# A change to a kernel

A Trainium2 kernel in raw Bass. Each change is traced through the code before it is run; then its result is given, and at the end why.

## The inputs

From the reference program:

~~~python
kernel_name = 'mk_xattn_seq_d1_seqx_r4_1eb0af'
~~~

The reference program's inputs, by name, type and shape:

~~~text
x: float32 [16, 128, 320]
ctx_768: float32 [16, 128, 192]
L0_xattn_Wq: float32 [320, 320]
L0_xattn_Wk: float32 [192, 320]
L0_xattn_Wv: float32 [192, 320]
L0_xattn_Wq_ca: float32 [4, 320]
L0_xattn_Wk_ca: float32 [192, 320]
L0_xattn_Wv_ca: float32 [192, 320]
L0_xattn_Wout: float32 [320, 320]
L0_xattn_b_out: float32 [320]
~~~

## The kernel

This version passes the check below. Parts that the changes do not touch are left out, as marked.

~~~python
from contextlib import ExitStack
import concourse.bass as bass
from concourse import mybir
F32 = mybir.dt.float32
F32R = mybir.dt.float32r
BF16 = mybir.dt.bfloat16
U32 = mybir.dt.uint32
ACT = mybir.ActivationFunctionType
ALU = mybir.AluOpType
AX = mybir.AxisListType
B, S, HID = 16, 128, 320
CAD, T = 192, 4
HEADS = 8
D = HID // HEADS
SCALE = float(D) ** -0.5
KEYS = S - T
PAIRS = B // 2
KC = 3 * D
NC = 3
# ... lines 20 to 26 left out
CP = 2
# ... lines 28 to 30 left out
KL = QW - QC
# ... lines 32 to 36 left out
BIAS_ROW = 96
X_SPLIT = 1 + XC
CTX_SPLIT = 1 + CP
P3_PART = [0, 0, 1, 1]
VW_PART = [0, 1, 0, 1]
class At:
    def __init__(self, j, a, b, kind):
        self.j, self.a, self.b, self.kind = j, a, b, kind
        self.par = b % 2
    def lin(self, per, off=0):
        if self.a == 0:
            return per * self.b + off
        return self.j * (per * self.a) + (per * self.b + off)
    def half(self, per, off=0):
        if self.a == 0:
            return per * (self.b // 2) + off
        return self.j * per + (per * (self.b // 2) + off)
    def next(self):
        return At(self.j, self.a, self.b + 1, "next")
class Ring:
    def __init__(self, prologue, first, mid, last, epilogue):
        self.lists = dict(prologue=prologue, first=first, mid=mid, last=last, epilogue=epilogue)
    def no(self, at, name):
        n = {k: len(v) for k, v in self.lists.items()}
        if at == "prologue":
            k = self.lists["prologue"].index(name)
            return k, k % 2
        if at == "epilogue":
            k = n["prologue"] + n["first"] + (PAIRS - 2) * n["mid"] + n["last"]
            k += self.lists["epilogue"].index(name)
            return k, k % 2
        k = self.lists[at.kind].index(name)
        if at.kind == "first":
            k += n["prologue"]
            return k, k % 2
        k += n["prologue"] + n["first"] - n["mid"]
        return at.lin(n["mid"], k), (n["mid"] * at.b + k) % 2
    def ago(self, at, name):
        if at.kind == "first":
            return self.no("prologue", name)
# ... lines 77 to 80 left out
LATE_D = [["v2T"], ["VW0", "VW1"], ["VW2", "VW3"], ["CA1"]]
def of_a(end, front):
    return end * ["P3T"] + front * ["QM", "MT", "XG", "QT01", "V0", "V1"]
def of_d(late, end, front):
    return (end * ["hsT0"] + ["PV0"] + late * LATE_D[0] + end * ["out0"]
            + front * ["KT2"] + late * LATE_D[1] + end * ["out1"] + ["PV1"]
            + front * ["KT01"] + late * LATE_D[2] + front * ["MsT"] + ["PV2"]
            + late * LATE_D[3] + ["PV3"])
RING_A = Ring(["QM", "MT", "k2T", "QT01", "G0", "V0", "G2", "V1", "XG"],
              of_a(0, 1), of_a(1, 1), of_a(1, 0), ["P3T"])
RING_D = Ring(["CA0", "MsT", "G1", "KT2", "KT01"],
              of_d(1, 0, 1), of_d(0, 1, 1), of_d(0, 1, 0), ["out0", "out1"])
def attention(nc, x, x_cols, x_heads, ctx_cols, ca_cols, ca_picked, Wq, WqT, Wk, Wv, Wq_ca, Wk_ca,
              Wv_ca, Wout, Wout_heads, masks_in, out):
    with ExitStack() as stack:
# ... lines 96 to 99 left out
        def sem(name):
            return stack.enter_context(nc.semaphore(name))
# ... lines 102 to 116 left out
        masks = sb("masks", [128, 2, NC, HEADS, T])
# ... lines 118 to 123 left out
        ca_rows = sb("ca_rows", [128, B, S], BF16)
        ca_now = sb("ca_now", [128, 2, 4, S], BF16)
# ... lines 126 to 140 left out
        k_blocks = sb("k_blocks", [KC, 2, 3, 2, KEYS])
        k_last = sb("k_last", [KL, 2, 2, 2, KEYS])
# ... lines 143 to 146 left out
        m_stack = sb("m_stack", [S, 2, HEADS, 32], BF16)
        m_rows = sb("m_rows", [128, 2, 2, S], BF16)
        neg_max = sb("neg_max", [S, HEADS])
        max_rest = sb("max_rest", [S, HEADS])
        probs = sb("probs", [S, HEADS, S])
        sums = sb("sums", [S, 2, HEADS])
        recip = sb("recip", [S, 2, HEADS])
        probsT = sb("probsT", [S, HEADS, S])
        hs = sb("hs", [S, 2, XC * XP])
        xg = sb("xg", [S, 2, HEADS, XW])
        by_tile = sb("by_tile", [S, 2, 2 * S])
        hsT_r = [sb(f"hsT_r{i}", [XP, 2, XC, S], F32R) for i in range(2)]
        by_head = sb("by_head", [S, 2, HEADS, HD])
        scores3 = sb("scores3", [S, 2, HT])
        max3 = sb("max3", [S, 2 * HEADS])
        less3 = sb("less3", [S, 2 * HEADS, T])
        exp3 = sb("exp3", [S, 2 * HEADS, T])
        sum3 = sb("sum3", [S, 2, 2 * HEADS])
# ... lines 165 to 169 left out
        turned = [ps("turned0"), ps("turned1")]
# ... lines 171 to 193 left out
        ctx_split = sem("ctx_split")
        x_split = sem("x_split")
        hs_twice = sem("hs_twice")
# ... lines 197 to 206 left out
        d_filled = sem("d_filled")
        d_drained = sem("d_drained")
        scored = sem("scored")
        maxed = sem("maxed")
        max_split = sem("max_split")
        stack_turned = sem("stack_turned")
        placed = sem("placed")
# ... lines 214 to 219 stand in the diff
        inverted = sem("inverted")
        scores3_made = sem("scores3_made")
        max3_made = sem("max3_made")
        less3_made = sem("less3_made")
        exp3_made = sem("exp3_made")
        sum3_made = sem("sum3_made")
# ... lines 226 to 238 left out
        def pairs(engine, body):
            body(At(0, 0, 0, "first"))
            with engine.Fori(0, (PAIRS - 2) // 2) as j:
                body(At(j, 2, 1, "mid"))
                body(At(j, 2, 2, "mid"))
            body(At(0, 0, PAIRS - 1, "last"))
        def unit(at, k):
            return at.lin(4, k)
        @block.sync
        def _(sp):
            def load_x(row, par):
                sp.dma_start(x_sb[:, par], x[bass.ds(row, 2)].rearrange("b s h -> s b h")) \
                    .then_inc(loaded_x[par], 16)
            def load_xT(pair):
                sp.dma_start(xT[:].rearrange("p c n -> p (c n)"),
                             x_cols[bass.ds(pair, 1)].rearrange("o p n -> (o p) n")) \
                    .then_inc(loaded_xT, 16)
            def load_ctx(pair):
                sp.dma_start(ctxT[:].rearrange("p c n -> p (c n)"),
                             ctx_cols[bass.ds(pair, 1)].rearrange("o p n -> (o p) n")) \
                    .then_inc(loaded_ctx, 16)
            def load_xh(pair):
                sp.dma_start(x_h[:].rearrange("p c n -> p (c n)"),
                             x_heads[bass.ds(pair, 1)].rearrange("o p n -> (o p) n")) \
                    .then_inc(loaded_xh, 16)
            def store(b, row):
                sp.dma_start(out[bass.ds(row, 1)].rearrange("b s h -> (b s) h"), out_sb[:, b, :]) \
# ... lines 266 to 281 left out
            sp.wait_ge(ctx_split, CTX_SPLIT)
            load_ctx(1)
            sp.wait_ge(a_filled, RING_A.no("prologue", "XG")[0] + 1)
# ... lines 285 to 287 left out
            def body(at):
                more, ahead = at.kind != "last", at.a != 0 or at.b + 2 < PAIRS
                first = at.kind == "first"
                if not first:
                    before = [fixed(at.lin(2, b - 2)) for b in range(2)]
                    out_made = [fixed(RING_D.no(at, f"out{b}")[0] + 1) for b in range(2)]
                    if more:
                        row = fixed(at.lin(2, 2))
                if more and ahead:
                    pair = fixed(at.lin(1, 2))
                    x_done = fixed(at.lin(X_SPLIT, 2 * X_SPLIT))
                    ctx_done = fixed(at.lin(CTX_SPLIT, 2 * CTX_SPLIT))
                    xg_made = fixed(RING_A.no(at, "XG")[0] + 1)
                if not first:
                    for b in range(2):
                        sp.wait_ge(d_drained, out_made[b])
                        store(b, before[b])
                    if more:
                        load_x(row, 1 - at.par)
                if more and ahead:
                    sp.wait_ge(x_split, x_done)
                    load_xT(pair)
                    sp.wait_ge(ctx_split, ctx_done)
# ... lines 311 to 313 left out
            body(At(0, 0, 0, "first"))
            sp.wait_ge(d_drained, RING_D.no(At(0, 0, 0, "first"), "VW3")[0] + 1)
# ... lines 316 to 321 left out
            with sp.Fori(0, (PAIRS - 2) // 2 - 1) as j:
                body(At(j, 2, 1, "mid"))
                body(At(j, 2, 2, "mid"))
            body(At(0, 0, PAIRS - 3, "mid"))
            body(At(0, 0, PAIRS - 2, "mid"))
            body(At(0, 0, PAIRS - 1, "last"))
            for b in range(2):
                sp.wait_ge(d_drained, RING_D.no("epilogue", f"out{b}")[0] + 1)
# ... lines 330 to 333 left out
        def _(pool):
            gp = nc.gpsimd
            gp.memset(ident[:], 0.0).then_inc(made, 1)
            pool.wait_ge(made, 1)
            gp.affine_select(out=ident[:], in_=ident[:], compare_op=ALU.not_equal, fill=1.0, base=0,
                             pattern=[[-1, 128]], channel_multiplier=1).then_inc(made, 1)
            pool.wait_ge(made, 2)
            gp.tensor_copy(ident16[:], ident[:]).then_inc(made, 1)
            gp.memset(m_stack[:, :, :, MAX_COL:], 0.0).then_inc(made, 1)
            pool.wait_ge(made, 4)
            gp.memset(m_stack[:, :, 0:4, MAX_COL:MAX_COL + 3], 1.0).then_inc(made, 1)
            gp.memset(m_stack[:, :, 4:8, MAX_COL + 3:MAX_COL + 6], 1.0).then_inc(made, 1)
            gp.memset(wk[:, :, HID:QW], 0.0).then_inc(zeroed, 1)
            gp.memset(zeros[:], 0.0).then_inc(zeroed, 1)
            gp.memset(xg[:, :, :, HD:HD + 1], 1.0)
            gp.memset(xg[:, :, :, HD + 1:], 0.0).then_inc(made, 1)
            pool.wait_ge(loaded_caT, 16)
            by_token = caT[:].rearrange("c r (b t) -> c r b t", t=T)
            for r in range(2):
                gp.tensor_tensor(ca_diff[:, r].rearrange("c (b t) -> c b t", t=TD),
# ... lines 354 to 356 left out
            for b in range(2):
                gp.memset(out_sb[:, b, 0:2], 0.0).then_inc(out_free[b], 16)
            def split(src, rest, parts, base, done):
                gp.tensor_tensor(parts[:, 0, :], src, zeros[:, 0:2 * HT], ALU.add).then_inc(done, 1)
                pool.wait_ge(done, base + 1)
                gp.tensor_tensor(rest[:, :], src, parts[:, 0, :], ALU.subtract).then_inc(done, 1)
                pool.wait_ge(done, base + 2)
                gp.tensor_tensor(parts[:, 1, :], rest[:, :], zeros[:, 0:2 * HT], ALU.add) \
                    .then_inc(done, 1)
                pool.wait_ge(done, base + 3)
            def low_inputs(at):
                for src, parts, per, done in ((xT, xT_r, X_SPLIT, x_split),
                                              (ctxT, ctxT_r, CTX_SPLIT, ctx_split)):
                    pool.wait_ge(done, at.lin(per, per + 1))
                    for c in range(per - 1):
                        gp.tensor_tensor(parts[1][:, c, :], src[:, c, :], parts[0][:, c, :],
                                         ALU.subtract).then_inc(done, 1)
            def stack_m(at):
                base = at.lin(9, 9)
                pool.wait_ge(a_drained, RING_A.no(at, "MT")[0] + 1)
                split(m[:, :], m_rest, m_parts, base, m_step)
                for slot, part in sorted(enumerate(M_PART), key=lambda sp: -sp[1]):
# ... lines 379 to 381 left out
                    if part == 2:
                        less = m_parts[:, 1, :].rearrange("k (bh t) -> k bh t", t=T)
                        gp.tensor_tensor(dst, src, less, ALU.subtract).then_inc(m_step, 1)
                    else:
                        gp.tensor_copy(dst, src).then_inc(m_step, 1)
            def low_weight(w, parts, full, n):
                pool.wait_ge(w_high, n)
                gp.tensor_tensor(parts[:, full + 1:], w[:, 0:full], parts[:, 0:full], ALU.subtract) \
                    .then_inc(w_parts, 1)
                pool.wait_ge(w_parts, 2 * n - 1)
                gp.tensor_tensor(parts[64:XP, full], w[64:XP, full], parts[64:XP, full],
                                 ALU.subtract).then_inc(w_parts, 1)
                pool.wait_ge(w_parts, 2 * n)
# ... lines 395 to 400 stand in the diff
            def body(at):
                if at.kind != "last":
                    low_inputs(at)
                if at.kind != "first":
# ... lines 405 to 410 stand in the diff
                if at.kind == "last":
                    pool.wait_ge(d_drained, RING_D.no(at, "PV3")[0] + 1)
                    twice(1)
            pairs(pool, body)
        @block.scalar
        def _(act):
            def copy(dst, src, scale=1.0):
                return nc.scalar.activation(dst, src, ACT.Copy, scale=scale)
            def piece(at, name):
                n, bank = RING_A.no(at, name)
# ... lines 421 to 428 left out
            copy(xT_r[0][:], xT[:]).then_inc(x_split, 1)
            act.wait_ge(loaded_ctx, 16)
            copy(ctxT_r[0][:], ctxT[:]).then_inc(ctx_split, 1)
            def high_weight(w, parts, full):
                copy(parts[:, 0:full + 1], w[:]).then_inc(w_high, 1)
# ... lines 434 to 436 left out
            def setup(name):
# ... lines 438 to 445 left out
                else:
                    ins = g_out(copy, src, int(name[1]))
                ins.then_inc(a_drained, 1)
            def front(at, name):
                par = 0 if at == "prologue" else 1 - at.par
                src = piece(at, name)
                if name == "MT":
                    ins = copy(m[:, :].rearrange("k (b n) -> k b n", b=2),
                               src[:, 0:2 * KL].rearrange("k (b n) -> k b n", b=2)[:, :, HID - QC:KL])
                elif name == "XG":
                    ins = copy(xg[:, :, :, 0:HD], src[:, 0:2 * HEADS * HD]
                               .rearrange("k (b h n) -> k b h n", b=2, h=HEADS))
                elif name == "QT01":
                    ins = copy(qT[:, par, 0:2, :], src[0:KC, :].rearrange("p (c n) -> p c n", c=2),
                               SCALE)
                elif name == "QM":
                    ins = copy(qT[0:KL, par, 2, :], src[0:KL, 0:2 * S], SCALE)
                ins.then_inc(a_drained, 1)
            def values(src, par, b):
                copy(v_sb[0:KEYS, par, b, :], src[0:KEYS, 0:HID]).then_inc(a_drained, 1)
# ... lines 466 to 469 left out
            def high_x(at):
                act.wait_ge(a_filled, RING_A.ago(at, "QT01")[0] + 1)
                act.wait_ge(loaded_xT, at.lin(16, 32))
                copy(xT_r[0][:], xT[:]).then_inc(x_split, 1)
            def high_ctx(at):
                act.wait_ge(a_filled, RING_A.ago(at, "V1")[0] + 1)
                act.wait_ge(loaded_ctx, at.lin(16, 32))
                copy(ctxT_r[0][:], ctxT[:]).then_inc(ctx_split, 1)
            def high_hidden(at, b):
                if b == 0:
                    n, bank = RING_D.no(at, "hsT0")
                    act.wait_ge(d_filled, n + 1)
# ... lines 482 to 485 left out
                copy(hsT_r[0][:, b], src[:, 0:XC * S].rearrange("p (c n) -> p c n", c=XC)) \
                    .then_inc(hs_high, 1)
            def exps_turned(n):
                for half in range(2):
                    act.wait_ge(turned_full, n * 2 + (half + 1))
                    nc.scalar.activation(probsT[:, 4 * half:4 * half + 4, :],
                                         turned[half].rearrange("k (h q) -> k h q", h=4), ACT.Exp) \
                        .then_inc(exped, 1)
# ... lines 494 to 502 left out
            front("prologue", "QM")
            act.wait_ge(loaded_wv, 16)
            high_weight(wv, wv_r, CP - 1)
            front("prologue", "MT")
            setup("k2T")
            front("prologue", "QT01")
# ... lines 509 to 512 left out
            front("prologue", "XG")
# ... lines 514 to 516 left out
                act.wait_ge(less3_made, at.lin(1, 1))
                nc.scalar.activation(exp3[:], less3[:], ACT.Exp, scale=SCALE).then_inc(exp3_made, 1)
            def copy_probs3(at):
                src = piece(at, "P3T")
                copy(probs3T[:, :, :], src[:, 0:2 * S].rearrange("p (b n) -> p b n", b=2)) \
                    .then_inc(a_drained, 1)
            def copy_tiles(at, k):
# ... lines 524 to 529 stand in the diff
                    high_x(at)
# ... lines 531 to 545 stand in the diff
                if more:
                    front(at, "QM")
                    front(at, "MT")
# ... lines 549 to 554 stand in the diff
                    front(at, "QT01")
            pairs(act, body)
            for b in range(2):
                act.wait_ge(last_turned, b + 1)
                copy(hsT_r[0][:, b], scores[b][:, 0:XC * S].rearrange("p (c n) -> p c n", c=XC)) \
                    .then_inc(hs_high, 1)
            copy_probs3("epilogue")
        @block.vector
        def _(dve):
            v = nc.vector
            def copy(dst, src):
                return v.tensor_copy(dst, src)
            def piece(at, name):
                n, bank = RING_D.no(at, name)
                dve.wait_ge(d_filled, n + 1)
# ... lines 570 to 574 left out
            v.memset(ca_now[:].bitcast(U32), 0)
# ... lines 576 to 578 left out
            v.tensor_tensor(wq[:, :, HID:QW].rearrange("p c (h t) -> p c h t", h=HEADS),
                            wca_t[:].unsqueeze(2).broadcast_to([XP, XC, HEADS, T]),
# ... lines 581 to 583 left out
            copy(wq_r[:, 0:XC], wq[:]).then_inc(wq_split, 1)
# ... lines 585 to 603 left out
                    wide = [t.rearrange("q (b t) -> q b t", t=T).unsqueeze(2)
                            .broadcast_to([S, B, 4, T])
                            for t in (ca_parts[:, 0, :], ca_parts[:, 1, :], ca_rest[:, :])]
                    if part == 2:
                        v.tensor_tensor(dst, wide[2], wide[1], ALU.subtract).then_inc(ca_split, 1)
                    else:
                        v.tensor_copy(dst, wide[part]).then_inc(ca_split, 1)
# ... lines 611 to 620 stand in the diff
                    if name == "v2T":
                        for c in range(NC):
                            rows = KC if c < NC - 1 else BIAS_ROW
                            ins = v.tensor_tensor(
                                v2_blocks[0:rows, c].rearrange("p b (h t) -> p b h t", h=HEADS),
                                src[0:rows, c * B * T:(c + 1) * B * T]
                                    .rearrange("p (b t) -> p b t", b=B)
                                    .unsqueeze(2).broadcast_to([rows, B, HEADS, T]),
                                hmask[0:rows, c].unsqueeze(1).broadcast_to([rows, B, HEADS, T]),
                                ALU.mult)
                    elif name == "CA1":
                        ins = ca_rows_out(src, 1)
                    else:
                        n = int(name[2])
                        copy(vw_parts[0][:, n, :], src[:, 0:HID]).then_inc(vw_high, 1)
# ... lines 636 to 638 left out
                    ins.then_inc(d_drained, 1)
            def front(at, name):
                par = 0 if at == "prologue" else 1 - at.par
                src = piece(at, name)
                if name == "KT01":
                    for j in range(3):
                        for c in range(2):
                            ins = v.tensor_scalar(
                                k_blocks[:, c, j],
                                src[0:KC, c * 2 * KEYS:(c + 1) * 2 * KEYS]
                                    .rearrange("p (b k) -> p b k", b=2),
                                hmask[:, 0, j, 0:1], None, ALU.mult)
                elif name == "KT2":
                    for j in range(2):
                        ins = v.tensor_scalar(
                            k_last[:, par, j],
                            src[0:KL, 0:2 * KEYS].rearrange("p (b k) -> p b k", b=2),
                            hmask[0:KL, 0, j, 0:1], None, ALU.mult)
                else:
                    ins = copy(m_rows[:, :, :, :],
                               src[:, 0:2 * S].bitcast(BF16)
                                   .rearrange("p (b g n) -> p b g n", b=2, g=2))
                ins.then_inc(d_drained, 1)
            def maxima(n, keys):
                for half in range(2):
                    dve.wait_ge(scored, n * 2 + (half + 1))
# ... lines 665 to 667 left out
            def split_max(at, b):
                done, base = at.lin(8, 4 * b), at.lin(2, b)
                part = ca_stack[:, bass.ds(base, 1), :, MAX_COL:MAX_COL + 6] \
# ... lines 671 to 674 left out
                copy(part[:, :, :, :, 0], whole).then_inc(max_split, 1)
# ... lines 676 to 679 left out
                copy(part[:, :, :, :, 1], rest).then_inc(max_split, 1)
# ... lines 681 to 683 left out
            def place(at, b):
                dve.wait_ge(stack_turned, at.lin(2, b + 1))
                src = scores[0].bitcast(BF16)
                for j in range(4):
                    rows = slice(32 * j, 32 * j + 32)
                    last = copy(ca_less[rows, j, :], src[rows, 0:S])
                last.then_inc(placed, 1)
            def turned_copy(n, keys):
                for half in range(2):
                    dve.wait_ge(turned_full, n * 2 + (half + 1))
                    copy(probsT[0:keys, 4 * half:4 * half + 4, :],
                         turned[half][0:keys, :].rearrange("k (h q) -> k h q", h=4)) \
                        .then_inc(turned_out, 1)
            def norm(at, k):
                n = unit(at, k)
                if k < 2:
                    src = piece(at, f"PV{k}")[:, 2 * S:4 * S] \
                        .rearrange("q (h n) -> q h n", h=HEADS)
                    v.reciprocal(recip[:, k, :], src[:, :, HD]).then_inc(inverted, 1)
                    dve.wait_ge(inverted, n + 1)
                    v.tensor_tensor(by_head[:, k], src[:, :, 0:HD],
                                    recip[:, k, :].unsqueeze(2).broadcast_to([S, HEADS, HD]),
                                    ALU.mult).then_inc(d_drained, 1)
# ... lines 707 to 711 left out
                v.tensor_tensor(hs[:, k - 2, 0:HID].rearrange("q (h d) -> q h d", h=HEADS),
                                src[:, 0:HID].rearrange("q (h d) -> q h d", h=HEADS),
                                recip[:, k % 2, :].unsqueeze(2).broadcast_to([S, HEADS, D]),
                                ALU.mult).then_inc(d_drained, 1)
            def over_heads(at, k):
                dve.wait_ge(d_drained, RING_D.no(at, f"PV{k}")[0] + 1)
# ... lines 718 to 720 left out
            def softmax3_start(at):
# ... lines 722 to 725 left out
                v.tensor_tensor(less3[:], src,
                                max3[:].unsqueeze(2).broadcast_to([S, 2 * HEADS, T]),
                                ALU.subtract).then_inc(less3_made, 1)
            def softmax3_end(at):
                dve.wait_ge(exp3_made, at.lin(1, 1))
                v.tensor_reduce(sum3[:, 0, :], exp3[:], AX.X, ALU.add).then_inc(sum3_made, 1)
                dve.wait_ge(sum3_made, at.lin(1, 1))
                v.reciprocal(sum3[:, 1, :], sum3[:, 0, :]).then_inc(inv3_made, 1)
                dve.wait_ge(inv3_made, at.lin(1, 1))
                v.tensor_tensor(p3[:].rearrange("q b (h t) -> q (b h) t", t=T), exp3[:],
                                sum3[:, 1, :].unsqueeze(2).broadcast_to([S, 2 * HEADS, T]),
                                ALU.mult).then_inc(probs3_made, 1)
                dve.wait_ge(probs3_made, at.lin(3, 1))
                wide = p3[:].unsqueeze(2).broadcast_to([S, 2, 2, HT])
                copy(probs3[:, :, 0:2, :], wide).then_inc(probs3_made, 1)
                dve.wait_ge(probs3_made, at.lin(3, 2))
                v.tensor_tensor(probs3[:, :, 2:4, :], wide, probs3[:, :, 0:2, :],
                                ALU.subtract).then_inc(probs3_made, 1)
            def low_hidden(at, b):
                src = piece(at, "hsT0") if b == 0 else scores[1]
                dve.wait_ge(hs_high, at.lin(2, b - 1))
                v.tensor_tensor(hsT_r[1][:, b], src[:, 0:XC * S].rearrange("p (c n) -> p c n", c=XC),
                                hsT_r[0][:, b], ALU.subtract) \
                    .then_inc(d_drained if b == 0 else hidden_low, 1)
# ... lines 750 to 754 left out
            def finish(at, b, par):
                src = piece(at, f"out{b}")
                if at == "epilogue":
# ... lines 758 to 762 left out
                v.tensor_tensor(out_sb[:, b, :], src[:, 0:HID], x_sb[:, par, b, :], ALU.add) \
                    .then_inc(d_drained, 1)
            def low_ctx():
                dve.wait_ge(ctx_split, 1)
                v.tensor_tensor(ctxT_r[1][:], ctxT[:], ctxT_r[0][:], ALU.subtract) \
                    .then_inc(ctx_split, CP)
            def stack_m():
                dve.wait_ge(a_drained, RING_A.no("prologue", "MT")[0] + 1)
                copy(m_parts[:, 0, :], m[:, :]).then_inc(m_step, 1)
# ... lines 772 to 775 left out
                copy(m_parts[:, 1, :], m_rest[:, :]).then_inc(m_step, 1)
# ... lines 777 to 779 left out
                for slot, part in enumerate(M_PART):
                    dst = m_stack[:, :, :, T * slot:T * slot + T].rearrange("k b h t -> k (b h) t")
                    if part == 2:
                        v.tensor_tensor(dst, wide[2], wide[1], ALU.subtract).then_inc(m_step, 1)
                    else:
                        copy(dst, wide[part]).then_inc(m_step, 1)
            dve.wait_ge(loaded_ca, 16)
# ... lines 787 to 793 stand in the diff
            maxima(0, S)
            split_max(At(0, 0, 0, "first"), 0)
            g_out(lambda o, i, mask: v.tensor_scalar(o, i, mask, None, ALU.mult),
                  piece("prologue", "G1"), 1).then_inc(d_drained, 1)
            front("prologue", "KT2")
            place(At(0, 0, 0, "first"), 0)
            front("prologue", "KT01")
            def body(at):
                more, first = at.kind != "last", at.kind == "first"
                maxima(unit(at, 1), S)
# ... lines 804 to 806 left out
                if more:
# ... lines 808 to 811 left out
                if not more:
# ... lines 813 to 818 left out
                if more:
                    front(at, "KT2")
                maxima(unit(at, 2), KEYS)
# ... lines 822 to 825 left out
                if more:
# ... lines 827 to 829 left out
                turned_copy(unit(at, 2), KEYS)
                maxima(unit(at, 3), KEYS)
                if not more:
                    norm(at, 1)
                    over_heads(at, 1)
                    softmax3_start(at)
                if more:
                    front(at, "KT01")
# ... lines 838 to 848 stand in the diff
                if first:
                    late(at, 3)
                if more:
                    place(at.next(), 0)
# ... lines 853 to 860 stand in the diff
            finish("epilogue", 1, (PAIRS - 1) % 2)
        @block.tensor
        def _(pe):
            mm = nc.tensor.matmul
            def fill_a(at, name):
                n, bank = RING_A.no(at, name)
# ... lines 867 to 869 left out
            def fill_d(at, name):
                n, bank = RING_D.no(at, name)
                if not (isinstance(n, int) and n < 2):
                    pe.wait_ge(d_drained, n - 1)
                return bank_d[bank]
            def got_a(at, name):
                pe.wait_ge(a_drained, RING_A.no(at, name)[0] + 1)
            def got_d(at, name):
                pe.wait_ge(d_drained, RING_D.no(at, name)[0] + 1)
            def turn(dst, src, rows, eye=None):
                return nc.tensor.transpose(dst, src, (ident if eye is None else eye)[0:rows, 0:rows])
# ... lines 881 to 885 left out
            def setup(name):
# ... lines 887 to 890 left out
                else:
# ... lines 892 to 894 left out
                    for c in range(NC):
                        rows, heads = (KC, 3) if c < 2 else (HID - 2 * KC, 2)
                        width = B * heads * TD
                        last = mm(dst[0:KC, c * B * 3 * TD:c * B * 3 * TD + width],
                                  wqT[0:rows, c, r * KC:(r + 1) * KC],
                                  k2_blocks[0:rows, c, :, 0:heads * TD], start=True, stop=True)
                last.then_inc(d_filled if name == "G1" else a_filled, 1)
# ... lines 902 to 911 left out
            def late(at, step):
                for name in LATE_D[step]:
# ... lines 914 to 916 left out
                    elif name[:2] == "VW":
# ... lines 918 to 921 left out
                        for c in range(NC):
                            rows = KC if c < NC - 1 else BIAS_ROW + 1
                            last = mm(dst[:, 0:HID],
                                      v2_blocks[0:rows, c, 4 * n:4 * n + 4, :]
                                          .rearrange("p b n -> p (b n)"),
                                      wout_heads[0:rows, c, :], start=c == 0, stop=c == NC - 1)
                    else:
                        last = turn_ca(dst, 1)
                    last.then_inc(d_filled, 1)
# ... lines 931 to 935 left out
            def front(at, name):
# ... lines 937 to 940 left out
                if name in ("QM", "QT01"):
                    if name == "QM":
                        pe.wait_ge(x_split, split(X_SPLIT))
                    for i, q in enumerate((2,) if name == "QM" else (0, 1)):
                        rows = KL if q == 2 else KC
                        last = passes(dst[0:rows, i * 2 * S:(i + 1) * 2 * S], X_PASSES,
                                      lambda w, half, c: wq_r[:, w, Q_CHUNKS[q]],
                                      lambda w, half, c: xT_r[half][:, c, :])
                elif name == "XG":
                    row = 0 if at == "prologue" else at.lin(2, 2)
                    pe.wait_ge(loaded_xh, split(16))
                    for b in range(2):
                        for r in range(NC):
                            heads = 3 if r < 2 else 2
                            last = mm(dst[:, (HEADS * b + 3 * r) * HD:(HEADS * b + 3 * r + heads) * HD],
                                      x_h[:, r, b * S:(b + 1) * S],
                                      g_blocks[:, r, bass.ds(row + b, 1), 0:heads, :]
                                          .rearrange("p b j n -> p (b j n)"),
                                      start=True, stop=True)
                elif name == "MT":
# ... lines 961 to 964 left out
                elif name in ("KT01", "KT2"):
                    if name == "KT2":
                        pe.wait_ge(ctx_split, split(CTX_SPLIT))
                    for i, k in enumerate((0, 1) if name == "KT01" else (2,)):
                        rows = KL if k == 2 else KC
                        last = passes(dst[0:rows, i * 2 * KEYS:(i + 1) * 2 * KEYS], C_PASSES,
                                      lambda w, half, c: wk_r[:, w, Q_CHUNKS[k]],
                                      lambda w, half, c: ctxT_r[half][:, c, :]
                                      .rearrange("p (b k) -> p b k", b=2)[:, :, 0:KEYS])
                elif name in ("V0", "V1"):
                    b = int(name[1])
                    last = passes(dst[0:KEYS, 0:HID], C_PASSES,
                                  lambda w, half, c: ctxT_r[half][:, c, b * S:b * S + KEYS],
# ... lines 978 to 986 left out
                last.then_inc(a_filled if a else d_filled, 1)
            def channel_scores(n, at, b):
                for half in range(2):
                    for k in range(4):
                        last = mm(scores[half][:, k * S:(k + 1) * S],
                                  ca_now[:, b, k, :], m_rows[:, b, half, :],
                                  start=True, stop=True)
                    last.then_inc(scored, 1)
            def turn_stack(at, b):
                pe.wait_ge(max_split, at.lin(8, 4 * b + 4))
                turn(scores[0].bitcast(BF16)[:, 0:S],
                     ca_stack[:, bass.ds(at.lin(2, b), 1)].rearrange("q o j n -> q (o j n)"),
                     S, ident16).then_inc(stack_turned, 1)
            def scores_turned(at, b):
                pe.wait_ge(placed, at.lin(2, b + 1))
                for half in range(2):
                    mm(turned[half][:, :], m_rows[:, b, half, :],
                       ca_less[:, :, :].rearrange("p j q -> p (j q)"), start=True, stop=True) \
                        .then_inc(turned_full, 1)
            def token_scores(at, b):
                tok = slice(b * S, (b + 1) * S)
                for half, runs in enumerate((((0, 0, 3), (1, 0, 1)), ((1, 1, 2), (2, 0, 2)))):
                    col = 0
                    for c, j, heads in runs:
                        width, rows = heads * KEYS, KL if c == 2 else KC
                        keys = k_last[:, at.par] if c == 2 else k_blocks[:, c]
                        last = mm(scores[half][:, col:col + width], qT[0:rows, at.par, c, tok],
# ... lines 1014 to 1016 left out
                    last.then_inc(scored, 1)
            def turn_probs(n, keys):
                for half in range(2):
                    pe.wait_ge(exped, n * 2 + (half + 1))
                    for k in range(4):
                        last = turn(turned[half][0:keys, k * S:(k + 1) * S],
                                    probs[:, 4 * half + k, 0:keys], S)
                    last.then_inc(turned_full, 1)
            def weigh_tiles(at, k):
                n = unit(at, k)
                dst = fill_d(at, f"PV{k}")
                for half in range(2):
                    pe.wait_ge(exped, n * 2 + (half + 1))
                    for j in range(4):
                        last = mm(dst[XW * j:XW * j + XW, half * S:(half + 1) * S],
                                  xg[:, k, 4 * half + j, :], probsT[:, 4 * half + j, :],
                                  start=True, stop=True)
                last.then_inc(tiles_weighed, 1)
            def turn_tiles(at, k):
                pe.wait_ge(tiles_out, at.lin(2, k + 1))
                dst = bank_d[RING_D.no(at, f"PV{k}")[1]]
                for half in range(2):
                    last = turn(dst[:, (2 + half) * S:(3 + half) * S],
                                by_tile[:, k, half * S:(half + 1) * S], S)
                last.then_inc(d_filled, 1)
            def weigh(at, k):
                b, keys = k % 2, KEYS
                dst = fill_d(at, f"PV{k}")
                for h in range(HEADS):
                    if h % 4 == 0:
# ... lines 1047 to 1054 stand in the diff
                    last = turn(dst[:, c * S:(c + 1) * S], hs[:, b, c * XP:(c + 1) * XP], S)
                return last
            def turn_hidden(at, b):
                if b == 0:
                    dst, done = fill_d(at, "hsT0"), d_filled
                else:
                    pe.wait_ge(maxed, at.lin(8, 4))
                    dst, done = scores[1], hidden_turned
                pe.wait_ge(hs_twice, at.lin(2, b - 1))
                turn_chunks(dst, b).then_inc(done, 1)
            def turn_last(b):
                pe.wait_ge(hs_twice, 2 * (PAIRS - 1) + b + 1)
                turn_chunks(scores[b], b).then_inc(last_turned, 1)
            def turn_probs3(at):
                dst = fill_a(at, "P3T")
                pe.wait_ge(probs3_made, 3 * PAIRS if at == "epilogue" else at.lin(3))
                for b in range(2):
                    last = turn(dst[:, b * S:(b + 1) * S],
                                probs3[:, b].rearrange("q j n -> q (j n)").bitcast(F32), S)
                last.then_inc(a_filled, 1)
            def add_probs3(at, b, dst, **group):
                got_a(at, "P3T")
                pe.wait_ge(vw_stacked, 16 * 16)
                seq = B - 2 + b if at == "epilogue" else at.lin(2, b - 2)
                return mm(dst[:, 0:HID], probs3T[:, b, :],
                          vw_stack[:, bass.ds(seq, 1), :].rearrange("p g n -> p (g n)"), **group)
            def add_hidden(at, b, dst, first, last):
                if at == "epilogue":
                    pe.wait_ge(last_low, b + 1)
                elif b == 0:
                    got_d(at, "hsT0")
                else:
                    pe.wait_ge(hidden_low, at.lin(1))
                pe.wait_ge(w_parts, 6)
# ... lines 1089 to 1103 stand in the diff
            pe.wait_ge(ca_split, 4 + len(CA_PART))
            dst = fill_d("prologue", "CA0")
            turn_ca(dst, 0).then_inc(d_filled, 1)
            front("prologue", "MT")
            setup("k2T")
            front("prologue", "QT01")
            pe.wait_ge(made, 6)
            front("prologue", "MsT")
            setup("G0")
            got_d("prologue", "MsT")
            channel_scores(0, At(0, 0, 0, "first"), 0)
            setup("G1")
            pe.wait_ge(w_parts, 4)
            front("prologue", "V0")
            front("prologue", "KT2")
            turn_stack(At(0, 0, 0, "first"), 0)
            setup("G2")
            front("prologue", "V1")
            front("prologue", "KT01")
            got_a("prologue", "G2")
            got_d("prologue", "G1")
            front("prologue", "XG")
            def body(at):
                more, first = at.kind != "last", at.kind == "first"
                scores_turned(at, 0)
# ... lines 1129 to 1135 stand in the diff
                if first:
                    turn_tiles(at, 0)
                    late(at, 0)
# ... lines 1139 to 1144 stand in the diff
                scores_turned(at, 1)
                if not first:
                    pe.wait_ge(hidden_low, at.lin(1))
                token_scores(at, 0)
                if first:
                    late(at, 1)
                else:
                    project(at, 1)
                weigh_tiles(at, 1)
                if more:
# ... lines 1155 to 1179 stand in the diff
                weigh(at, 3)
            pairs(pe, body)
            dst = fill_d("epilogue", "out0")
            add_hidden("epilogue", 0, dst, True, False)
            turn_last(1)
            turn_probs3("epilogue")
            add_probs3("epilogue", 0, dst, start=False, stop=True).then_inc(d_filled, 1)
            dst = fill_d("epilogue", "out1")
            add_probs3("epilogue", 1, dst, start=True, stop=False)
            add_hidden("epilogue", 1, dst, False, True).then_inc(d_filled, 1)
def kernel(**inputs):
# ... lines 1191 to 1195 left out
    def by_chunks(a, chunks, rows):
        full = np.zeros((chunks * rows,) + a.shape[1:], a.dtype)
        full[:a.shape[0]] = a
        return full.reshape(chunks, rows, *a.shape[1:]).swapaxes(0, 1)
# ... lines 1200 to 1209 left out
    ca = ctx[:, KEYS:].reshape(B * T, CAD).T
    picked = np.linspace(0, CAD - 1, S).astype(np.int64)
    heads_out = by_chunks(w["Wout"], NC, KC).copy()
    heads_out[BIAS_ROW, NC - 1] = w["b_out"]
    own = np.zeros((HID, HEADS, T), np.float32)
    for h in range(HEADS):
        own[h * D:(h + 1) * D, h] = 1.0
    masks = np.zeros((128, 2, NC, HEADS, T), np.float32)
    masks[:, 0] = twice(own)
    masks[0:KC, 1] = by_chunks(own, NC, KC)
    sent = {
# ... lines 1221 to 1225 left out
        "ca_picked": ca[picked],
# ... lines 1227 to 1238 left out
    for name, a in sent.items():
        a = np.ascontiguousarray(a)
        arrays[f"in_{name}"] = a
        args.append(nc.dram_tensor(f"in_{name}", a.shape, mb.dt.from_np(a.dtype), kind="ExternalInput").ap())
    args.append(nc.dram_tensor("out_0", (B, S, HID), mb.dt.float32, kind="ExternalOutput").ap())
# ... lines 1244 to 1246 left out
~~~

## The check

Each version is built for the chip and then run in the instruction-level simulator with its race detector on. The run must end, and the outputs must be finite and agree with the reference within bounds. A version can fail by a data race, a semaphore race, a deadlock, NaN or inf, wrong values, a read of memory that it has not written, or a refusal by the build. The simulator fills memory that was never written with NaN and refuses most reads of bytes that still belong to an earlier tile.

## Change 1, to the kernel above

~~~diff
--- before.py
+++ after.py
@@ -214,6 +214,7 @@
         exped = sem("exped")
         turned_full = sem("turned_full")
         turned_out = sem("turned_out")
+        picked = sem("picked")
         ca_diff_made = sem("ca_diff_made")
         tiles_weighed = sem("tiles_weighed")
         tiles_out = sem("tiles_out")
@@ -395,6 +396,18 @@
             low_weight(wk, wk_r, CP - 1, 1)
             low_weight(wv, wv_r, CP - 1, 2)
             low_weight(wout, wout_r, XC - 1, 3)
+            def pick_ca(at):
+                pool.wait_ge(scored, at.lin(8, 4))
+                pool.wait_ge(ctx_split, at.lin(CTX_SPLIT, 2 * CTX_SPLIT))
+                if at.kind != "first":
+                    pool.wait_ge(hs_twice, at.lin(2))
+                if at.kind != "first":
+                    pool.wait_ge(d_drained, RING_D.no(At(0, 0, 0, "first"), "CA1")[0] + 1)
+                for j in range(4):
+                    rows = slice(32 * j, 32 * j + 32)
+                    gp.tensor_copy(ca_now[rows, :, j, :],
+                                   ca_rows[rows, bass.ds(at.lin(2, 2), 2), :]).then_inc(picked, 1)
+                    pool.wait_ge(picked, at.lin(4, j + 1))
             def twice(b):
                 gp.tensor_tensor(hs[:, b, HID:], hs[:, b, HID - 64:HID], zeros[:, 0:64], ALU.add) \
                     .then_inc(hs_twice, 1)
@@ -405,6 +418,7 @@
                     pool.wait_ge(d_drained, RING_D.ago(at, "PV3")[0] + 1)
                     twice(1)
                 if at.kind != "last":
+                    pick_ca(at)
                     stack_m(at)
                 pool.wait_ge(d_drained, RING_D.no(at, "PV2")[0] + 1)
                 twice(0)
@@ -524,6 +538,12 @@
                 n, bank = RING_D.no(at, f"PV{k}")
                 act.wait_ge(tiles_weighed, at.lin(2, k + 1))
                 copy(by_tile[:, k, :], bank_d[bank][:, 0:2 * S]).then_inc(tiles_out, 1)
+            def copy_turned(n):
+                for half in range(2):
+                    act.wait_ge(turned_full, n * 2 + (half + 1))
+                    copy(probsT[0:KEYS, 4 * half:4 * half + 4, :],
+                         turned[half][0:KEYS, :].rearrange("k (h q) -> k h q", h=4)) \
+                        .then_inc(turned_out, 1)
             def body(at):
                 more, first = at.kind != "last", at.kind == "first"
                 if more:
@@ -531,15 +551,15 @@
                 if not first:
                     values_before(at, 0)
                     values_before(at, 1)
+                exps_turned(unit(at, 0))
                 if more:
                     high_ctx(at)
-                exps_turned(unit(at, 0))
                 if not first:
                     high_hidden(at, 0)
-                    copy_probs3(at)
                 copy_tiles(at, 0)
                 if not first:
                     high_hidden(at, 1)
+                    copy_probs3(at)
                 exps_turned(unit(at, 1))
                 exps(unit(at, 2), 0, KEYS)
                 copy_tiles(at, 1)
@@ -549,6 +569,7 @@
                     front(at, "XG")
                     exps3(at)
                 exps(unit(at, 3), 1, KEYS)
+                copy_turned(unit(at, 3))
                 if not more:
                     exps3(at)
                 if more:
@@ -611,10 +632,6 @@
             def ca_rows_out(src, n):
                 return copy(ca_rows[:, 8 * n:8 * n + 8, :],
                             src.bitcast(BF16).rearrange("p (b q) -> p b q", b=8))
-            def pick_ca(row):
-                for j in range(4):
-                    rows = slice(32 * j, 32 * j + 32)
-                    copy(ca_now[rows, :, j, :], ca_rows[rows, bass.ds(row, 2), :])
             def late(at, step):
                 for name in LATE_D[step]:
                     src = piece(at, name)
@@ -787,7 +804,9 @@
             stack_ca()
             ca_rows_out(piece("prologue", "CA0"), 0).then_inc(d_drained, 1)
             dve.wait_ge(d_drained, RING_D.no("prologue", "CA0")[0] + 1)
-            pick_ca(0)
+            for j in range(4):
+                rows = slice(32 * j, 32 * j + 32)
+                copy(ca_now[rows, :, j, :], ca_rows[rows, 0:2, :])
             stack_m()
             low_ctx()
             front("prologue", "MsT")
@@ -838,11 +857,8 @@
                 if first:
                     late(at, 2)
                 if more:
-                    softmax3_end(at)
-                    pick_ca(at.lin(2, 2))
                     front(at, "MsT")
                 norm(at, 2)
-                turned_copy(unit(at, 3), KEYS)
                 if more:
                     maxima(unit(at, 4), S)
                     split_max(at.next(), 0)
@@ -853,8 +869,7 @@
                 else:
                     last_hidden(0)
                 norm(at, 3)
-                if not more:
-                    softmax3_end(at)
+                softmax3_end(at)
             pairs(dve, body)
             last_hidden(1)
             finish("epilogue", 0, (PAIRS - 1) % 2)
@@ -1047,8 +1062,6 @@
                         pe.wait_ge(turned_out, at.lin(4, 2 * b + (h // 4 + 1)))
                     last = mm(dst[:, h * D:(h + 1) * D], probsT[0:keys, h, :],
                               v_sb[0:keys, at.par, b, h * D:(h + 1) * D], start=True, stop=True)
-                    if k == 3 and h == HEADS - 2 and at.kind != "last":
-                        turn_stack(at.next(), 0)
                 last.then_inc(d_filled, 1)
             def turn_chunks(dst, b):
                 for c in range(XC):
@@ -1089,15 +1102,18 @@
                 for i, (w, half, c) in enumerate(X_PASSES):
                     ins = mm(dst[:, 0:HID], hsT_r[half][:, b, c, :], wout_r[:, w, :],
                              start=first and i == 0, stop=last and i == len(X_PASSES) - 1)
-                    if b == 0 and i == 2 and at != "epilogue":
+                    if b == 0 and i == 3 and at != "epilogue":
+                        turn_tiles(at, 0)
                         turn_stack(at, 1)
                 return ins
             def project(at, b):
                 dst = fill_d(at, f"out{b}")
-                add_probs3(at, b, dst, start=True, stop=False)
                 if b == 0:
-                    turn_tiles(at, 0)
-                add_hidden(at, b, dst, False, True).then_inc(d_filled, 1)
+                    add_hidden(at, b, dst, True, False)
+                    add_probs3(at, b, dst, start=False, stop=True).then_inc(d_filled, 1)
+                else:
+                    add_probs3(at, b, dst, start=True, stop=False)
+                    add_hidden(at, b, dst, False, True).then_inc(d_filled, 1)
             pe.wait_ge(made, 3)
             pe.wait_ge(wq_split, 4)
             front("prologue", "QM")
@@ -1129,7 +1145,6 @@
                 channel_scores(unit(at, 1), at, 1)
                 if not first:
                     turn_hidden(at, 0)
-                    turn_probs3(at)
                 if first:
                     pe.wait_ge(made, 7)
                 weigh_tiles(at, 0)
@@ -1139,6 +1154,7 @@
                     turn_stack(at, 1)
                 else:
                     turn_hidden(at, 1)
+                    turn_probs3(at)
                     project(at, 0)
                 if more:
                     front(at, "KT2")
@@ -1155,25 +1171,27 @@
                     front(at, "QM")
                 turn_tiles(at, 1)
                 turn_probs(unit(at, 2), KEYS)
+                if more:
+                    front(at, "MT")
                 token_scores(at, 1)
-                if more:
-                    front(at, "MT")
                 if more:
                     front(at, "KT01")
                     front(at, "XG")
                 if first:
                     late(at, 2)
                 if more:
-                    front(at, "QT01")
                     front(at, "MsT")
                 weigh(at, 2)
                 turn_probs(unit(at, 3), KEYS)
                 if more:
                     got_d(at, "MsT")
+                    pe.wait_ge(picked, at.lin(4, 4))
                     channel_scores(unit(at, 4), at.next(), 0)
                     if first:
                         late(at, 3)
+                    front(at, "QT01")
                     front(at, "V0")
+                    turn_stack(at.next(), 0)
                     front(at, "V1")
                 else:
                     turn_last(0)
~~~

### Trace

1. Hunks in diff order.
- New semaphore `picked`.
- Pool gains `pick_ca(at)`: reads `ca_rows`, writes `ca_now`, +4 `picked` per pair. It is called before `stack_m`.
- ACT gains `copy_turned`: `turned` to `probsT`, +2 `turned_out`.
- ACT body: `exps_turned(unit 0)` goes before `high_ctx`, and `copy_probs3` after `high_hidden(at, 1)`. `copy_turned(unit 3)` follows `exps(unit 3)`.
- DVE loses `pick_ca` and `turned_copy(unit 3)`. Its setup copy is inlined, and `softmax3_end` goes last in every body.
- PE: `turn_stack(next, 0)` leaves `weigh` and comes after V0. `turn_tiles(at, 0)` moves inside `add_hidden` at i == 3, with `turn_stack(at, 1)`. `project(0)` does hidden first, then probs3. `turn_probs3` comes after `turn_hidden(1)`, MT before `token_scores(1)`, QT01 after `channel_scores(unit 4)`. A `picked` wait is added.

2. Do the ring lists, which are unchanged, still match fill order? RING_A mid: P3T, QM, MT, XG, QT01, V0, V1. PE now fills P3T, QM, MT, XG, QT01, V0, V1, and ACT drains V0, V1 (previous), P3T, QM, MT, XG, QT01. RING_D mid: hsT0, PV0, out0, KT2, out1, PV1, KT01, MsT, PV2, PV3. The `d_filled` of PV0 comes from `turn_tiles`, now inside `add_hidden`, while out0's comes from `add_probs3` afterwards. Order kept. With late pieces, first has VW2, VW3, MsT, PV2, CA1, PV3, as PE issues them.

3. Is opening out0 before PV0 is turned safe in PSUM? `fill_d` waits `d_drained >= n - 1`, that is hsT0 drained. hsT0 and out0 share a parity; PV0 has the other. The transposes at i == 3 therefore clear bits in PV0's bank and in `scores[0]`, never in the open out0 group. `start` is set only at i == 0, then `add_probs3(start=False, stop=True)` adds on. By the Trainium skill's page on PSUM, clearing is confined to the bank written, so the partial sum survives. The full value of `X_PASSES` is unseen; three high chunks plus the low chunks that Pool and DVE produce give more than four passes.

4. Does PV0's later completion block DVE? PV0 now needs `got_d(hsT0)` first. DVE must drain hsT0 before PV0 for the counts of `d_drained` to hold, and `low_hidden(0)` waits only for PE's `d_filled` of hsT0 and for `hs_high`, from ACT's `high_hidden(0)`. ACT's `copy_tiles(0)` comes next and needs `tiles_weighed`, which PE issued before `turn_hidden(1)`. Then `high_hidden(1)`, P3T. PE orders them hsT1, P3T, out0. No cycle. DVE lines 804 to 829 are left out, but PV0, stack turn, out0 keep their old relative order.

5. Pool `pick_ca` counts. Body b: `low_inputs` raises `ctx_split` from 3b+4 to 3b+6, which equals `at.lin(3, 6)`. `hs_twice`: body 0 makes 1; body 1 `twice(1)` makes 2 = `at.lin(2)`; body b makes 2b. `picked`: 4b+1 to 4b+4; PE waits 4b+4. Body 7 does not call it, and PE waits only if `more`. All reachable.

6. WAR on `ca_now`: the readers are `channel_scores` of units 0 and 1. `scored` gains 2 per unit, 8 per pair, so `at.lin(8, 4)` means both units have completed. The next readers come after the `picked` wait. In body 0 Pool reads `ca_rows` 2:4, written with CA0; PE passed `got_d(MsT)` before `scored`, and MsT is drained by DVE after CA0 and after the setup copy into `ca_now`. That also orders the WAW.

7. Does DVE's CA1 copy race with Pool's body 0 read? It writes rows 8:16 of `ca_rows`, while Pool reads 2:4: disjoint bytes. From body 1 on, Pool waits for CA1. Row 2b+2 reaches at most 14 at b = 6. Both operands are SBUF bf16 [32, 2, 128], legal for GpSimd, and the four copies do not read each other.

8. Could Pool starve PE? Pool: `low_inputs`, `twice(1)`, pick, `stack_m`. `low_inputs` needs ACT's `high_ctx`, now behind `exps_turned(unit 0)`, which needs `scores_turned(at, 0)`, PE's first work in the body. `scored` 8b+4 comes from `channel_scores(unit 1)`, before PE's `hs_twice` waits. MsT comes much later. Clear.

9. `turned_out` now has two incrementers. DVE makes 4p+1 and 4p+2 for unit 2, and ACT 4p+3 and 4p+4. ACT waits for `turned_full` of unit 3, which PE raises only after `weigh(2)` waited for 4p+2. The next pair's DVE increments follow PE's `weigh(3)` wait for 4p+4. The waits cannot be met by the wrong engine.

10. `probsT` and `turned`: ACT writes `probsT` for unit 3 after `weigh(2)`'s matmuls, again through `turned_full`; matmuls complete in order per the Trainium skill's TensorE page. `scores_turned` of the next body rewrites `turned` after `weigh(3)` waited for both ACT copies.

11. The removed `turned_copy(3)` also carried a wait on `turned_full`. Does DVE overwrite `neg_max` while ACT's `exps(unit 3)` reads it? `maxima(unit 4)` waits for `scored`, from a `channel_scores` issued after `turn_probs(3)`, which waits for `exped` of unit 3. Ordered.

12. `softmax3_end` at the end of body b: `exp3_made` b+1 comes from ACT's `exps3`, before `exps(unit 3)` or, in body 7, after `copy_turned`. `probs3` is rewritten after `norm(3)` waited for PV3, filled after P3T had read it. `turn_probs3` in body b waits 3b; the epilogue waits 24 = 3·8. The next `less3` and `exp3` writes follow in DVE order and through `less3_made`.

13. QT01 and V: ACT drains QT01 after `copy_turned(3)`; PE's V1 fill needs QT01 drained, and `turn_probs(3)` was already issued. `high_x` still waits for QT01's fill, protecting `xT_r`; V1's wait gives `qT` to the next body. MT's early fill needs P3T drained (XG in body 0), done by ACT without `token_scores(1)`. MT's own input lines are left out.

14. `turn_stack(next, 0)` needs `max_split` 8(b+1)+4, from `maxima(unit 4)`, whose scores PE issued earlier. `place` then precedes `norm(3)`; in body 0, late(3)'s CA1 is filled before. In body 7 DVE's `last_hidden(0)` waits for ACT, which needs only `copy_turned`, `exps3` and `turn_last(0)`. All precede `weigh(3)` on PE.

15. No fault was found. The riskiest access is Pool's write of `ca_now`, closed by `pool.wait_ge(scored, at.lin(8, 4))` and PE's `pe.wait_ge(picked, at.lin(4, 4))`. The remaining risk lies in unseen DVE and MT lines. The forecast is a pass.

Verdict before the run: it passes the check (chance of passing: 87 in 100).

### Result

The version passed the check. It also gave the right result on a Trainium2 chip.

## Why change 1 passed

A near version failed with a data race:

~~~text
RaceCondition: Serialization hazard (Pool instruction with Q7 core 2 reading SBUF partitions 32-47 then Pool instruction with Q7 core 0 reading SBUF partitions 32-47): the earlier instruction is Pool instruction #30 and engine Pool is only synchronized with Pool instructions through #25 when the current instruction issues; two Q7 cores both reading, or both writing, the same 16 SBUF partitions at the same time can corrupt data and hang the Pool engine (seen on trn2 hardware). Make the Pool engine wait for the earlier instruction's completion before it issues the current one.
Earlier instruction:
[cut]
~~~

From that version to this one:

~~~diff
--- before.py
+++ after.py
@@ -399,11 +399,14 @@
             def pick_ca(at):
                 pool.wait_ge(scored, at.lin(8, 4))
+                pool.wait_ge(ctx_split, at.lin(CTX_SPLIT, 2 * CTX_SPLIT))
+                if at.kind != "first":
+                    pool.wait_ge(hs_twice, at.lin(2))
                 if at.kind != "first":
                     pool.wait_ge(d_drained, RING_D.no(At(0, 0, 0, "first"), "CA1")[0] + 1)
                 for j in range(4):
                     rows = slice(32 * j, 32 * j + 32)
-                    last = gp.tensor_copy(ca_now[rows, :, j, :],
-                                          ca_rows[rows, bass.ds(at.lin(2, 2), 2), :])
-                last.then_inc(picked, 1)
+                    gp.tensor_copy(ca_now[rows, :, j, :],
+                                   ca_rows[rows, bass.ds(at.lin(2, 2), 2), :]).then_inc(picked, 1)
+                    pool.wait_ge(picked, at.lin(4, j + 1))
             def twice(b):
                 gp.tensor_tensor(hs[:, b, HID:], hs[:, b, HID - 64:HID], zeros[:, 0:64], ALU.add) \
@@ -1183,5 +1186,5 @@
                 if more:
                     got_d(at, "MsT")
-                    pe.wait_ge(picked, at.lin(1, 1))
+                    pe.wait_ge(picked, at.lin(4, 4))
                     channel_scores(unit(at, 4), at.next(), 0)
                     if first:
~~~

The fragile place is the partition slicing on Pool. By the message, two Q7 cores must not both read the same 16 partitions unordered, and cores are counted from the operand's start partition. `low_inputs` works on full-height tiles, so core 2 reads partitions 32-47. In `pick_ca`, the copy with `j` = 1 starts at partition 32, so core 0 reads them.

The near version put no wait on Pool's own work before the copies. Its `scored` wait orders PE, not `low_inputs`. The message gives #30 with Pool synchronized only through #25. Likely #30 is the last of five `low_inputs` subtracts in body 0, and the later instruction is the `j` = 1 copy.

Here `pool.wait_ge(ctx_split, at.lin(CTX_SPLIT, 2 * CTX_SPLIT))` requires 3b+6, which is reached only by the increments of the two `ctxT` subtracts, the last of those five; the three `xT` subtracts before them count on `x_split`. `pool.wait_ge(hs_twice, at.lin(2))` requires 2b and does the same for `twice(1)`. After the copies, `pool.wait_ge(picked, at.lin(4, j + 1))` ends at 4b+4, so the full-height `stack_m` cannot overlap them. The copies themselves touch disjoint partitions. A version lacking only one of these waits was not run. The GPSIMD page agrees that consecutive Pool instructions are no barrier between cores.

The trace in hindsight. The forecast was right. No step reached the point the near version failed on, though. Step 5 counted `ctx_split` 3b+6, `hs_twice` 2b and `picked` 4b+4 correctly, but only as reachable values, never as fences on Pool's own earlier work. Step 7 checked operand legality and overlap between the four copies, but not which Q7 core serves partitions 32-47 in the neighbours. Step 6 correctly settled the reuse of `ca_now` across engines. Steps 3, 4, 11 and 13 leaned on left-out lines: the length of `X_PASSES`, part of the DVE body, the `exps` helper and MT's inputs. The pass settles them for the simulator, and the reported chip run gave the right result.

To carry over. When work moves to Pool in slices that do not start at partition 0, map each slice's Q7 cores from its own start partition.
